# Conditioned per-sample channel mixing, then a top-2 LoRA expert layer with residual

A Trainium2 kernel in raw Bass, and a series of changes to it. Each change is traced through the code, then its result is given.

A small MLP and softmax give eight attention weights per sample; PE combines them with the mixing kernels held in `mixk` to fill `agg`, while ScalarE and VectorE split the weights and left operands into high and low f32r parts. Base-weight group g is transposed by PE into `acc[g % 2]`, copied to `w_hi` by ScalarE and reduced to its remainder in `w_lo` by VectorE, with `w_tr`, `w_hi_set` and `w_lo_set` counting the halves. GpSimd handles pieces 2 and 3 of `mixk` and the LoRA remainders, and SP issues the loads. The main loop runs over 64 tiles of two samples: PE mixes the next tile while it multiplies the current one, VectorE routes the top two experts, and the up-projection is added into the same PSUM banks before the residual. All order between engines comes from explicit semaphore counts.

## The reference

~~~python
import numpy as np
import jax
import jax.numpy as jnp
def _softmax(x, axis=-1):
    return jax.nn.softmax(x, axis=axis)
def _gelu(x):
    return jax.nn.gelu(x, approximate=True)
def _silu(x):
    return jax.nn.silu(x)
def _sigmoid(x):
    return jax.nn.sigmoid(x)
def _layernorm(x, axis=-1, eps=1e-05):
    m = jnp.mean(x, axis=axis, keepdims=True)
    v = jnp.var(x, axis=axis, keepdims=True)
    return (x - m) / jnp.sqrt(v + eps)
def _scatter_add(tgt, idx, src, axis=0):
    return tgt.at[idx].add(src)
def _segment_sum(src, seg, n):
    return jax.ops.segment_sum(src, seg, n)
kernel_name = 'mk_adaln_ffn_d1_seqx_r4_8b305b'
def setup_inputs(seed: int=0):
    np.random.seed(seed)
    _w = jnp.asarray
    def _rec_inputs():
        import jax
        import jax.numpy as jnp
        _rk = jax.random.key(seed)
        x = -0.000125 + 0.9999 * jax.random.normal(jax.random.fold_in(_rk, 1), (128, 64, 1024), jnp.float32)
        _lenS = 64 - jax.random.randint(jax.random.fold_in(_rk, 7), (128,), 0, max(1, 64 // 4) + 1, jnp.int32)
        _lenS2 = 64 - jax.random.randint(jax.random.fold_in(_rk, 8), (128,), 0, max(1, 64 // 4) + 1, jnp.int32)
        cond_128 = 0.0061147 + 1.02565 * jax.random.normal(jax.random.fold_in(_rk, 11), (128, 128), jnp.float32)
        return (x, cond_128)
    x, cond_128 = _rec_inputs()
    def _L0_cond_setup():
        import jax, jax.numpy as jnp
        import numpy as np
        K = 8
        T = 1.0
        D_EMBD = 128
        IN_C = 64
        OUT_C = 64
        BS = 32
        H = 1024
        HID = 128
        key = jax.random.key(seed)
        ks = jax.random.split(key, 10)
        s = lambda fan_in: 1.0 / np.sqrt(fan_in)
        return {'x': jax.random.normal(ks[0], (BS, IN_C, H), dtype=jnp.float32), 'embedding': jax.random.normal(ks[1], (BS, D_EMBD), dtype=jnp.float32), 'W0': jax.random.normal(ks[2], (D_EMBD, HID), dtype=jnp.float32) * s(D_EMBD), 'b0': jnp.zeros((HID,), dtype=jnp.float32), 'W1': jax.random.normal(ks[3], (HID, HID), dtype=jnp.float32) * s(HID), 'b1': jnp.zeros((HID,), dtype=jnp.float32), 'W2': jax.random.normal(ks[4], (HID, K), dtype=jnp.float32) * s(HID), 'b2': jnp.zeros((K,), dtype=jnp.float32), 'weight': jax.random.normal(ks[5], (K, OUT_C, IN_C, 1), dtype=jnp.float32) * s(IN_C), 'bias_k': jax.random.normal(ks[6], (K, OUT_C), dtype=jnp.float32) * 0.1}
    _L0_cond_all = _L0_cond_setup()
    _L0_cond_in = {k: v for k, v in _L0_cond_all.items() if k in ('W0', 'b0', 'W1', 'b1', 'W2', 'b2', 'weight', 'bias_k')}
    del _L0_cond_all
    def _L0_ffn_setup():
        import jax, jax.numpy as jnp
        import numpy as np
        R = 16
        ALPHA = 32
        SCALING = ALPHA / R
        E = 8
        TOP_K = 2
        key = jax.random.key(seed)
        ks = jax.random.split(key, 5)
        B, S, D = (4, 512, 1024)
        x = jax.random.normal(ks[0], (B, S, D), dtype=jnp.float32)
        base_W = jax.random.normal(ks[1], (D, D), dtype=jnp.float32) * 0.02
        router_W = jax.random.normal(ks[2], (E, D), dtype=jnp.float32) * 0.02
        lora_A = jax.random.normal(ks[3], (E, D, R), dtype=jnp.float32) * 0.02
        lora_B = jax.random.normal(ks[4], (E, R, D), dtype=jnp.float32) * 0.02
        return {'x': x, 'base_W': base_W, 'router_W': router_W, 'lora_A': lora_A, 'lora_B': lora_B}
    _L0_ffn_all = _L0_ffn_setup()
    _L0_ffn_in = {k: v for k, v in _L0_ffn_all.items() if k in ('base_W', 'router_W', 'lora_A', 'lora_B')}
    del _L0_ffn_all
    return {'x': x, 'cond_128': cond_128, 'L0_cond_W0': _L0_cond_in['W0'], 'L0_cond_b0': _L0_cond_in['b0'], 'L0_cond_W1': _L0_cond_in['W1'], 'L0_cond_b1': _L0_cond_in['b1'], 'L0_cond_W2': _L0_cond_in['W2'], 'L0_cond_b2': _L0_cond_in['b2'], 'L0_cond_weight': _L0_cond_in['weight'], 'L0_cond_bias_k': _L0_cond_in['bias_k'], 'L0_ffn_base_W': _L0_ffn_in['base_W'], 'L0_ffn_router_W': _L0_ffn_in['router_W'], 'L0_ffn_lora_A': _L0_ffn_in['lora_A'], 'L0_ffn_lora_B': _L0_ffn_in['lora_B']}
def reference(x, cond_128, L0_cond_W0, L0_cond_b0, L0_cond_W1, L0_cond_b1, L0_cond_W2, L0_cond_b2, L0_cond_weight, L0_cond_bias_k, L0_ffn_base_W, L0_ffn_router_W, L0_ffn_lora_A, L0_ffn_lora_B):
    import jax
    import jax.numpy as jnp
    def _L0_cond_ref(x, embedding, W0, b0, W1, b1, W2, b2, weight, bias_k):
        import jax, jax.numpy as jnp
        import numpy as np
        K = 8
        T = 1.0
        D_EMBD = 128
        IN_C = 64
        OUT_C = 64
        BS = 32
        H = 1024
        HID = 128
        h = jax.nn.gelu(embedding @ W0 + b0, approximate=False)
        h = jax.nn.gelu(h @ W1 + b1, approximate=False)
        att = jax.nn.softmax((h @ W2 + b2) / T, axis=-1)
        agg_w = jnp.einsum('bk,koi->boi', att, weight[..., 0])
        agg_b = att @ bias_k
        out = jnp.einsum('boi,bih->boh', agg_w, x) + agg_b[:, :, None]
        return out
    def _L0_ffn_ref(x, base_W, router_W, lora_A, lora_B):
        import jax, jax.numpy as jnp
        import numpy as np
        R = 16
        ALPHA = 32
        SCALING = ALPHA / R
        E = 8
        TOP_K = 2
        base = jnp.einsum('bsd,od->bso', x, base_W)
        logits = jnp.einsum('bsd,ed->bse', x, router_W)
        probs = jax.nn.softmax(logits.astype(jnp.float32), axis=-1)
        top_vals, top_idx = jax.lax.top_k(probs, TOP_K)
        rw = top_vals / jnp.sum(top_vals, axis=-1, keepdims=True)
        w_dense = jnp.sum(jax.nn.one_hot(top_idx, E, dtype=rw.dtype) * rw[..., None], axis=-2).astype(x.dtype)
        mid = jnp.einsum('bsd,edr->bser', x, lora_A)
        mid = mid * w_dense[..., None]
        inc = jnp.einsum('bser,erd->bsd', mid, lora_B)
        return base + inc * SCALING
    x = x + _L0_ffn_ref(_L0_cond_ref(x, cond_128, L0_cond_W0, L0_cond_b0, L0_cond_W1, L0_cond_b1, L0_cond_W2, L0_cond_b2, L0_cond_weight, L0_cond_bias_k), L0_ffn_base_W, L0_ffn_router_W, L0_ffn_lora_A, L0_ffn_lora_B)
    return x
_drawn_inputs = setup_inputs
def setup_inputs(seed=0):
    import zlib
    import numpy as np
    out = dict(_drawn_inputs(seed))
    spreads = {'L0_cond_b0': (0.0, 0.789), 'L0_cond_b1': (0.0, 0.468), 'L0_cond_b2': (0.0, 0.448)}
    factors = {}
    for name, (base, spread) in spreads.items():
        noise = np.random.default_rng([zlib.crc32(name.encode()), seed]).standard_normal(out[name].shape)
        drawn = base * np.exp(spread * noise) if base else spread * noise
        out[name] = jnp.asarray(drawn.astype(out[name].dtype))
    for name, factor in factors.items():
        out[name] = (out[name] * factor).astype(out[name].dtype)
    return out
~~~

## The kernel

This version passes the check below.

~~~python
import concourse.bass as bass
from concourse import mybir
from contextlib import ExitStack
def adaln_ffn_kernel(nc, x, cond, w0, b0, w1, b1, w2, b2, weight, bias_k, base_w, router_w, lora_a, lora_b, out):
    f32, f32r = mybir.dt.float32, mybir.dt.float32r
    ALU, ACT, AX = mybir.AluOpType, mybir.ActivationFunctionType, mybir.AxisListType
    B, C, D = x.shape
    P = 128
    PAR = P // C
    NT = B // PAR
    NC = D // P
    K = weight.shape[0]
    E, _, R = lora_a.shape
    ER = E * R
    NW = D + ER + E
    GW = -(-NW // 3 // 4) * 4
    GROUPS = [(0, GW), (GW, 2 * GW), (2 * GW, NW)]
    SIDE = D - 2 * GW
    SCALING = 32 / 16
    BANK = 512
    HALF = NC // 2
    XR = 4
    TOP = 2
    OG = BANK // B
    NA = C // PAR // OG
    Q = 32
    W_AFTER_AGG = {n: n + 1 for n in range(1, D // P - 2)}
    MK = 4
    x_t = x.rearrange("(t b) c d -> t (b c) d", b=PAR)
    out_t = out.rearrange("(t b) c d -> t (b c) d", b=PAR)
    bias_dram = nc.dram_tensor("bias_rows", [NT, PAR * C], f32)
    ctx = ExitStack()
    with ctx:
        def sb(name, shape, dt=f32):
            return ctx.enter_context(nc.sbuf_tensor(name, shape, dt))
        def sem(name):
            return ctx.enter_context(nc.semaphore(name))
        w_hi = sb("w_hi", [P, NC, NW], f32r)
        w_lo = sb("w_lo", [P, NC, NW], f32r)
        lb_hi = sb("lb_hi", [ER, D], f32r)
        lb_lo = sb("lb_lo", [ER, D], f32r)
        agg = sb("agg", [P, NT, C])
        x_sb = sb("x_sb", [P, XR, D])
        bias_sb = sb("bias_sb", [P, XR, P])
        mix_w = sb("mix_w", [P, XR, P])
        y_sum = sb("y_sum", [P, 2, BANK])
        y_hi = sb("y_hi", [P, 2, D], f32r)
        y_lo = sb("y_lo", [P, 2, D], f32r)
        out_sb = sb("out_sb", [P, 2, D])
        logits = sb("logits", [P, E])
        neg_max = sb("neg_max", [P, 1])
        beats = sb("beats", [P, E, 2 * E])
        ties = sb("ties", [P, E, E])
        earlier = sb("earlier", [P, E, E])
        rank = sb("rank", [P, E])
        chosen = sb("chosen", [P, E])
        exps = sb("exps", [P, E])
        picked = sb("picked", [P, E])
        total = sb("total", [P, 1])
        inv_total = sb("inv_total", [P, 1])
        gate = sb("gate", [P, E])
        mid = sb("mid", [P, ER])
        mid_hi = sb("mid_hi", [ER, P], f32r)
        mid_lo = sb("mid_lo", [ER, P], f32r)
        w_stage = sb("w_stage", [P, D // P, D])
        la_raw = sb("la_raw", [P, NC, E, R])
        lb_raw = out_sb[:, 0, :]
        rw_raw = out_sb[0:E, 1, :]
        mixk_raw = x_sb[:, :, :].rearrange("p s d -> p (s d)")
        mixk = sb("mixk", [P, C * C], f32r)
        att_rep = sb("att_rep", [P, P])
        att_parts = sb("att_parts", [P, B], f32r)
        ident = sb("ident", [P, P])
        warm = sb("warm", [P, 1])
        cond_sb = sb("cond_sb", [P, P])
        cond_t = sb("cond_t", [P, P])
        w0_sb, w1_sb = sb("w0_sb", [P, P]), sb("w1_sb", [P, P])
        w2_sb = sb("w2_sb", [P, K])
        b0_sb, b1_sb = sb("b0_sb", [P, 1]), sb("b1_sb", [P, 1])
        b2_sb = sb("b2_sb", [P, K])
        h1, h2 = sb("h1", [P, P]), sb("h2", [P, P])
        att = sb("att", [P, K])
        att_nm = sb("att_nm", [P, 1])
        att_sum = sb("att_sum", [P, 1])
        att_t = sb("att_t", [K, B])
        bk_sb = sb("bk_sb", [K, C])
        bias_rows = sb("bias_rows_sb", [B, C])
        acc = [[ctx.enter_context(nc.psum_tensor(f"acc{s}{h}", [P, BANK], f32)) for h in range(3)] for s in range(2)]
        y_ps = [ctx.enter_context(nc.psum_tensor(f"y_ps{h}", [P, BANK], f32)) for h in range(2)]
        side = [acc[s][2] for s in range(2)]
        MID = slice(SIDE, SIDE + ER)
        mid_ps = y_ps[1][:, 0:P]
        cond_in, mix_in, bk_in, rw_in, la_in, lb_in = (sem(n) for n in (
            "cond_in", "mix_in", "bk_in", "rw_in", "la_in", "lb_in"))
        mlp_in = [sem(f"mlp_in{n}") for n in range(3)]
        w_in = [sem(f"w_in{s}") for s in range(D // P)]
        zeros_set, consts_set = sem("zeros_set"), sem("consts_set")
        cond_on_pe, cond_t_ready = sem("cond_on_pe"), sem("cond_t_ready")
        mlp_mm, mlp_act, att_step, att_exp = sem("mlp_mm"), sem("mlp_act"), sem("att_step"), sem("att_exp")
        att_tr, att_t_ready, bias_mm, bias_ready, bias_out = (sem(n) for n in (
            "att_tr", "att_t_ready", "bias_mm", "bias_ready", "bias_out"))
        w_tr, w_hi_set, w_lo_set = sem("w_tr"), sem("w_hi_set"), sem("w_lo_set")
        rw_tr, rw_hi_set, rw_lo_set = sem("rw_tr"), sem("rw_hi_set"), sem("rw_lo_set")
        la_hi_set, la_lo_set, lb_hi_set, lb_lo_set = (sem(n) for n in (
            "la_hi_set", "la_lo_set", "lb_hi_set", "lb_lo_set"))
        mixk_zero, mixk_hi_set, mixk_set, mixk_hi_pool, mixk_pool, att_hi_set, att_lo_set = (sem(n) for n in (
            "mixk_zero", "mixk_hi_set", "mixk_set", "mixk_hi_pool", "mixk_pool", "att_hi_set", "att_lo_set"))
        agg_mm, agg_act, agg_dve = sem("agg_mm"), sem("agg_act"), sem("agg_dve")
        x_in = [sem(f"x_in{s}") for s in range(XR)]
        mix_w_in = [sem(f"mix_w_in{s}") for s in range(XR)]
        MIX_W = 16 * (PAR + 1)
        mixed, y_sum_ready, y_hi_ready, y_lo_ready = (sem(n) for n in (
            "mixed", "y_sum_ready", "y_hi_ready", "y_lo_ready"))
        main_done, route_step, exps_ready, mid_tr, mid_hi_ready, mid_lo_ready = (sem(n) for n in (
            "main_done", "route_step", "exps_ready", "mid_tr", "mid_hi_ready", "mid_lo_ready"))
        up_done, out_ready = sem("up_done"), sem("out_ready")
        out_stored = [sem(f"out_stored{s}") for s in range(2)]
        ROUTE = 12
        def from_tile(t, n):
            return t >= n if isinstance(t, int) else True
        def before_tile(t, n):
            return t < n if isinstance(t, int) else True
        def over_tiles(eng, body):
            for t in range(XR):
                body(t, t)
            with eng.Fori(1, NT // XR - 1) as i:
                for k in range(XR):
                    body(i * XR + k, k)
            for t in range(NT - XR, NT):
                body(t, t % XR)
        def mixk_piece(m):
            return slice(m * C * C // MK, (m + 1) * C * C // MK)
        def agg_out(eng, n):
            eng.wait_ge(agg_act, PAR * (n + (n + 1) // 2))
            if n > 1:
                eng.wait_ge(agg_dve, PAR * (n // 2))
        def take_agg(copy, n, o, taken):
            for b in range(PAR):
                src = y_ps[n % 2][o * C:(o + 1) * C, :].rearrange("i (j t b) -> i b t j", j=OG, b=PAR)
                dst = agg[b * C:(b + 1) * C, :, :].rearrange("i t (n j o) -> i n o t j", j=OG, o=PAR)
                copy(dst[:, n, o, :, :], src[:, b, :, :]).then_inc(taken, 1)
        block = ctx.enter_context(nc.Block())
        @block.sync
        def _(sp):
            sp.dma_start(cond_sb[:, :], cond).then_inc(cond_in, 16)
            sp.dma_start(w0_sb[:, :], w0).then_inc(mlp_in[0], 16)
            sp.dma_start(b0_sb[:, :], b0.rearrange("(p a) -> p a", a=1)).then_inc(mlp_in[0], 16)
            sp.dma_start(w1_sb[:, :], w1).then_inc(mlp_in[1], 16)
            sp.dma_start(b1_sb[:, :], b1.rearrange("(p a) -> p a", a=1)).then_inc(mlp_in[1], 16)
            sp.dma_start(w2_sb[:, :], w2).then_inc(mlp_in[2], 16)
            sp.dma_start(b2_sb[:, :], b2.partition_broadcast(P)).then_inc(mlp_in[2], 16)
            sp.dma_start(bk_sb[:, :], bias_k).then_inc(bk_in, 16)
            for g in range(D // P):
                sp.dma_start(w_stage[:, g, :], base_w[g * P:(g + 1) * P, :]).then_inc(w_in[g], 16)
                if g == 0:
                    sp.wait_ge(mixk_zero, 2)
                    for q in range(P // Q):
                        sp.dma_start(mixk_raw[q * Q:q * Q + K, :],
                                     weight.rearrange("k o i a -> k (o i a)")).then_inc(mix_in, 16)
            sp.dma_start(rw_raw[:, :], router_w).then_inc(rw_in, 16)
            for c in range(NC):
                sp.dma_start(la_raw[:, c, :, :],
                             lora_a[:, c * P:(c + 1) * P, :].rearrange("e p r -> p e r")).then_inc(la_in, 16)
            def mixing_weights(t, k):
                for b in range(PAR):
                    part = slice(b * C, (b + 1) * C)
                    sp.dma_start(mix_w[part, k, part], agg[part, t, :]).then_inc(mix_w_in[k], 16)
                sp.dma_start(bias_sb[:, k, :], bias_dram[t, :].partition_broadcast(P)).then_inc(mix_w_in[k], 16)
            def load(t, k):
                sp.wait_ge(out_ready, 3 * (t - XR) + 3)
                sp.dma_start(x_sb[:, k, :], x_t[t, :, :]).then_inc(x_in[k], 16)
                mixing_weights(t, k)
            sp.wait_ge(bias_ready, 1)
            sp.dma_start(bias_dram.rearrange("t (b c) -> (t b) c", b=PAR), bias_rows[:, :]).then_inc(bias_out, 16)
            sp.wait_ge(mixk_set, MK // 2)
            sp.wait_ge(mixk_pool, MK // 2)
            sp.dma_start(x_sb[:, 0, :], x_t[0, :, :]).then_inc(x_in[0], 16)
            sp.dma_start(lb_raw[:, :], lora_b.rearrange("e r d -> (e r) d")).then_inc(lb_in, 16)
            sp.wait_ge(bias_out, 16)
            sp.dma_start(bias_sb[:, 0, :], bias_dram[0, :].partition_broadcast(P)).then_inc(mix_w_in[0], 16)
            agg_out(sp, NA)
            sp.wait_ge(zeros_set, 4)
            for k in range(1, XR):
                sp.dma_start(x_sb[:, k, :], x_t[k, :, :]).then_inc(x_in[k], 16)
                mixing_weights(k, k)
            with sp.Fori(1, NT // XR) as i:
                for k in range(XR):
                    load(i * XR + k, k)
        @block.gpsimd
        def _(pool):
            nc.gpsimd.memset(ident[:, :], 0.0).then_inc(zeros_set, 1)
            nc.gpsimd.memset(earlier[:, :, :], 1.0).then_inc(zeros_set, 1)
            pool.wait_ge(zeros_set, 2)
            nc.gpsimd.affine_select(out=ident[:, :], in_=ident[:, :], compare_op=ALU.not_equal, fill=1.0,
                                    base=0, pattern=[[-1, P]], channel_multiplier=1).then_inc(consts_set, 1)
            nc.gpsimd.affine_select(out=earlier[:, :, :], in_=earlier[:, :, :], compare_op=ALU.is_gt, fill=0.0,
                                    base=0, pattern=[[1, E], [-1, E]], channel_multiplier=0).then_inc(consts_set, 1)
            nc.gpsimd.memset(mixk_raw[:, C * C // 2:], 0.0).then_inc(mixk_zero, 1)
            nc.gpsimd.memset(att_rep[:, :], 0.0).then_inc(zeros_set, 1)
            nc.gpsimd.memset(mix_w[:, :, :], 0.0).then_inc(zeros_set, 1)
            pool.wait_ge(mix_in, 16 * P // Q)
            for m in range(MK // 2, MK):
                cols = mixk_piece(m)
                if m > MK // 2:
                    pool.wait_ge(mixk_pool, m - MK // 2)
                nc.gpsimd.tensor_copy(mixk[:, cols], mixk_raw[:, cols]).then_inc(mixk_hi_pool, 1)
                pool.wait_ge(mixk_hi_pool, m - MK // 2 + 1)
                nc.gpsimd.tensor_tensor(mixk[2 * Q:, cols], mixk_raw[2 * Q:, cols], mixk[2 * Q:, cols].bitcast(f32),
                                        ALU.subtract).then_inc(mixk_pool, 1)
            pool.wait_ge(mixk_pool, MK // 2)
            pool.wait_ge(la_hi_set, 1)
            nc.gpsimd.tensor_tensor(w_lo[:, :, D:D + ER], la_raw[:, :, :, :].rearrange("p c e r -> p c (e r)"),
                                    w_hi[:, :, D:D + ER].bitcast(f32), ALU.subtract).then_inc(la_lo_set, 1)
            pool.wait_ge(lb_in, 16)
            nc.gpsimd.tensor_copy(lb_hi[:, :], lb_raw[:, :]).then_inc(lb_hi_set, 1)
            pool.wait_ge(lb_hi_set, 1)
            nc.gpsimd.tensor_tensor(lb_lo[:, :], lb_raw[:, :], lb_hi[:, :].bitcast(f32),
                                    ALU.subtract).then_inc(lb_lo_set, 1)
        @block.tensor
        def _(pe):
            def transpose_w(g):
                pe.wait_ge(w_in[g], 16)
                for h in range(2):
                    if g >= 2:
                        pe.wait_ge(w_lo_set, 2 * (g - 2) + h + 1)
                    for j in range(HALF):
                        c = h * HALF + j
                        last = nc.tensor.transpose(acc[g % 2][h][:, j * P:(j + 1) * P],
                                                   w_stage[:, g, c * P:(c + 1) * P], ident[:, :])
                    last.then_inc(w_tr, 1)
            def mixing_kernels(n):
                m = n * MK // NA
                if m < MK // 2:
                    pe.wait_ge(mixk_set, m + 1)
                else:
                    pe.wait_ge(mixk_pool, m - MK // 2 + 1)
                if n >= 2:
                    agg_out(pe, n - 1)
                for j in range(OG):
                    o = (OG * n + j) * PAR * C
                    last = nc.tensor.matmul(y_ps[n % 2][:, j * B:(j + 1) * B], mixk[:, o:o + PAR * C],
                                            att_parts[:, :], start=True, stop=True)
                last.then_inc(agg_mm, 1)
            pe.wait_ge(consts_set, 2)
            pe.wait_ge(cond_in, 16)
            nc.tensor.transpose(side[0][:, 0:P], cond_sb[:, :], ident[:, :]).then_inc(cond_on_pe, 1)
            pe.wait_ge(cond_t_ready, 1)
            pe.wait_ge(mlp_in[0], 32)
            nc.tensor.matmul(side[1][:, 0:P], w0_sb[:, :], cond_t[:, :], start=True, stop=True).then_inc(mlp_mm, 1)
            pe.wait_ge(mlp_act, 1)
            pe.wait_ge(mlp_in[1], 32)
            nc.tensor.matmul(side[0][:, 0:P], w1_sb[:, :], h1[:, :], start=True, stop=True).then_inc(mlp_mm, 1)
            pe.wait_ge(mlp_act, 2)
            pe.wait_ge(mlp_in[2], 32)
            nc.tensor.matmul(side[1][:, 0:K], h2[:, :], w2_sb[:, :], start=True, stop=True).then_inc(mlp_mm, 1)
            transpose_w(0)
            pe.wait_ge(att_step, 4)
            nc.tensor.transpose(side[0][:, 0:B], att_rep[:, :], ident[:, :]).then_inc(att_tr, 1)
            transpose_w(1)
            pe.wait_ge(bk_in, 16)
            pe.wait_ge(att_t_ready, 1)
            pe.wait_ge(att_lo_set, 2)
            nc.tensor.matmul(side[0][:, 0:C], att_t[:, :], bk_sb[:, :], start=True, stop=True).then_inc(bias_mm, 1)
            for n in range(NA):
                mixing_kernels(n)
                if n in W_AFTER_AGG:
                    transpose_w(W_AFTER_AGG[n])
            pe.wait_ge(rw_in, 16)
            for c in range(NC):
                last = nc.tensor.transpose(side[1][:, c * E:(c + 1) * E], rw_raw[:, c * P:(c + 1) * P],
                                           ident[0:E, 0:E])
            last.then_inc(rw_tr, 1)
            def mix_chunk(t, k, c):
                h, j = c // HALF, c % HALF
                if c == 0:
                    pe.wait_ge(x_in[k], (t - k) * (16 // XR) + 16)
                    pe.wait_ge(mix_w_in[k], (t - k) * (MIX_W // XR) + MIX_W)
                if j == 0:
                    if isinstance(t, int) and t == 0:
                        agg_out(pe, NA)
                    else:
                        pe.wait_ge(y_sum_ready, 2 * (t - 1) + h + 1)
                    if h == 1 and from_tile(t, 2):
                        pe.wait_ge(mid_hi_ready, t - 1)
                        pe.wait_ge(mid_lo_ready, t - 1)
                last = nc.tensor.matmul(y_ps[h][:, j * P:(j + 1) * P], x_sb[:, k, c * P:(c + 1) * P], mix_w[:, k, :],
                                        start=True, stop=True)
                if j == HALF - 1:
                    last.then_inc(mixed, 1)
            def main_chunk(t, k, c):
                if c % HALF == 0:
                    pe.wait_ge(y_hi_ready, 2 * t + c // HALF + 1)
                    pe.wait_ge(y_lo_ready, 2 * t + c // HALF + 1)
                if c == 0 and from_tile(t, 2):
                    pe.wait_ge(out_ready, 3 * (t - 2) + 3)
                last = main_products(k, c, range(3))
                if c == NC - 1:
                    last.then_inc(main_done, 1)
            def main_products(k, c, groups):
                s = k % 2
                for y, w, first, final in ((y_hi, w_hi, True, False), (y_hi, w_lo, False, False),
                                           (y_lo, w_hi, False, True)):
                    for g in groups:
                        a, z = GROUPS[g]
                        last = nc.tensor.matmul(acc[s][g][:, 0:z - a], y[:, s, c * P:(c + 1) * P], w[:, c, a:z],
                                                start=(c == 0 and first), stop=(c == NC - 1 and final))
                return last
            def transpose_mid(t, k):
                pe.wait_ge(route_step, ROUTE * t + ROUTE)
                pe.wait_ge(y_sum_ready, 2 * min(t + 1, NT - 1) + 2 if isinstance(t, int) else 2 * t + 4)
                nc.tensor.transpose(mid_ps, mid[:, :], ident[:, :]).then_inc(mid_tr, 1)
            def up(t, k):
                pe.wait_ge(mid_hi_ready, t + 1)
                pe.wait_ge(mid_lo_ready, t + 1)
                if isinstance(t, int) and t == 0:
                    pe.wait_ge(lb_lo_set, 1)
                for g in range(3):
                    up_group(k, g)
            def up_group(k, g):
                a, z = GROUPS[g][0], min(GROUPS[g][1], D)
                for m, w, final in ((mid_hi, lb_hi, False), (mid_hi, lb_lo, False), (mid_lo, lb_hi, True)):
                    last = nc.tensor.matmul(acc[k % 2][g][:, 0:z - a], m[:, :], w[:, a:z], start=False, stop=final,
                                            skip_group_check=True)
                last.then_inc(up_done, 1)
            for c in range(NC):
                mix_chunk(0, 0, c)
            transpose_w(D // P - 1)
            pe.wait_ge(w_hi_set, 2 * NC)
            pe.wait_ge(w_lo_set, 2 * NC)
            pe.wait_ge(rw_hi_set, 1)
            pe.wait_ge(rw_lo_set, 1)
            pe.wait_ge(la_lo_set, 1)
            def tile(t, k):
                if isinstance(t, int) and t == NT - 1:
                    return last_tile(t, k)
                for c in range(NC):
                    main_chunk(t, k, c)
                    mix_chunk(t + 1, (k + 1) % XR, c)
                    if c == 2 and from_tile(t, 1):
                        transpose_mid(t - 1, (k - 1) % XR)
                    if c == 4 and from_tile(t, 1):
                        up(t - 1, (k - 1) % XR)
            def last_tile(t, k):
                pe.wait_ge(out_ready, 3 * (t - 2) + 3)
                first, second = range(HALF), range(HALF, NC)
                for g, chunks in ((2, first), (1, first), (2, second), (1, second), (0, first), (0, second)):
                    if g == 2:
                        pe.wait_ge(y_hi_ready, 2 * t + chunks[0] // HALF + 1)
                        pe.wait_ge(y_lo_ready, 2 * t + chunks[0] // HALF + 1)
                    for c in chunks:
                        last = main_products(k, c, (g,))
                    if (g, chunks) == (1, first):
                        transpose_mid(t - 1, (k - 1) % XR)
                    if (g, chunks) == (2, second):
                        last.then_inc(main_done, 1)
                        up(t - 1, (k - 1) % XR)
                    if (g, chunks) == (0, first):
                        transpose_mid(t, k)
                pe.wait_ge(mid_hi_ready, t + 1)
                pe.wait_ge(mid_lo_ready, t + 1)
                for g in (2, 1, 0):
                    up_group(k, g)
            over_tiles(pe, tile)
        @block.scalar
        def _(act):
            nc.scalar.activation(warm[:, :], nc.const_aps.tensor(0.0, (P, 1)), ACT.Gelu)
            def take_w(g):
                for h in range(2):
                    act.wait_ge(w_tr, 2 * g + h + 1)
                    nc.scalar.activation(w_hi[:, h * HALF:(h + 1) * HALF, g * P:(g + 1) * P],
                                         acc[g % 2][h][:, :].rearrange("p (c n) -> p c n", c=HALF),
                                         ACT.Copy).then_inc(w_hi_set, 1)
            act.wait_ge(mlp_mm, 1)
            nc.scalar.activation(h1[:, :], side[1][:, 0:P], ACT.Gelu, bias=b0_sb[:, :]).then_inc(mlp_act, 1)
            act.wait_ge(mlp_mm, 2)
            nc.scalar.activation(h2[:, :], side[0][:, 0:P], ACT.Gelu, bias=b1_sb[:, :]).then_inc(mlp_act, 1)
            nc.scalar.activation(warm[:, :], nc.const_aps.tensor(0.0, (P, 1)), ACT.Exp)
            act.wait_ge(att_step, 2)
            nc.scalar.activation(exps[:, :], att[:, :], ACT.Exp, bias=att_nm[:, :],
                                 accum_out=att_sum[:, :]).then_inc(att_exp, 1)
            def mixk_high(m):
                nc.scalar.activation(mixk[:, mixk_piece(m)], mixk_raw[:, mixk_piece(m)],
                                     ACT.Copy).then_inc(mixk_hi_set, 1)
            act.wait_ge(mix_in, 16 * P // Q)
            mixk_high(0)
            take_w(0)
            act.wait_ge(att_tr, 1)
            nc.scalar.activation(att_parts[:, :], side[0][:, 0:B], ACT.Copy).then_inc(att_hi_set, 1)
            mixk_high(1)
            take_w(1)
            for n in range(NA):
                act.wait_ge(agg_mm, n + 1)
                take_agg(nc.scalar.copy, n, 0, agg_act)
                if n % 2 == 0:
                    take_agg(nc.scalar.copy, n, 1, agg_act)
                if n in W_AFTER_AGG:
                    take_w(W_AFTER_AGG[n])
            agg_out(act, NA)
            act.wait_ge(zeros_set, 4)
            for b in range(PAR):
                part = slice(b * C, (b + 1) * C)
                nc.scalar.copy(mix_w[part, 0, part], agg[part, 0, :]).then_inc(mix_w_in[0], 16)
            act.wait_ge(la_in, 16 * NC)
            nc.scalar.activation(w_hi[:, :, D:D + ER], la_raw[:, :, :, :].rearrange("p c e r -> p c (e r)"),
                                 ACT.Copy).then_inc(la_hi_set, 1)
            act.wait_ge(rw_tr, 1)
            nc.scalar.activation(w_hi[:, :, D + ER:NW], side[1][:, 0:NC * E].rearrange("p (c e) -> p c e", c=NC),
                                 ACT.Copy).then_inc(rw_hi_set, 1)
            def split_y(t, k, h):
                act.wait_ge(y_sum_ready, 2 * t + h + 1)
                if from_tile(t, 2):
                    act.wait_ge(main_done, t - 1)
                nc.scalar.activation(y_hi[:, k % 2, h * BANK:(h + 1) * BANK], y_sum[:, h, :],
                                     ACT.Copy).then_inc(y_hi_ready, 1)
            def exponents(t, k):
                act.wait_ge(route_step, ROUTE * t + 2)
                nc.scalar.activation(exps[:, :], logits[:, :], ACT.Exp, bias=neg_max[:, :]).then_inc(exps_ready, 1)
            def split_mid(t, k):
                act.wait_ge(mid_tr, t + 1)
                if from_tile(t, 1):
                    act.wait_ge(up_done, 3 * t)
                nc.scalar.activation(mid_hi[:, :], mid_ps, ACT.Copy).then_inc(mid_hi_ready, 1)
            split_y(0, 0, 0)
            take_w(D // P - 1)
            def tile(t, k):
                if from_tile(t, 1):
                    exponents(t - 1, (k - 1) % XR)
                split_y(t, k, 1)
                if from_tile(t, 1):
                    split_mid(t - 1, (k - 1) % XR)
                if before_tile(t, NT - 1):
                    split_y(t + 1, (k + 1) % XR, 0)
                if isinstance(t, int) and t == NT - 1:
                    exponents(t, k)
                if from_tile(t, 1):
                    store(t - 1, (k - 1) % XR)
            def store(t, k):
                act.wait_ge(out_ready, 3 * t + 3)
                act.dma_start(out_t[t, :, :], out_sb[:, k % 2, :]).then_inc(out_stored[k % 2], 16)
            over_tiles(act, tile)
            split_mid(NT - 1, (NT - 1) % XR)
            for n, g in enumerate((2, 1, 0)):
                a, z = GROUPS[g][0], min(GROUPS[g][1], D)
                act.wait_ge(out_ready, 3 * (NT - 1) + n + 1)
                act.dma_start(out_t[NT - 1, :, a:z], out_sb[:, (NT - 1) % 2, a:z]).then_inc(out_stored[1], 16)
            act.wait_ge(out_stored[0], 16 * (NT // 2))
            act.wait_ge(out_stored[1], 16 * (NT // 2 - 1 + 3))
        @block.vector
        def _(dve):
            def take_w(g):
                for h in range(2):
                    dve.wait_ge(w_hi_set, 2 * g + h + 1)
                    w = (slice(None), slice(h * HALF, (h + 1) * HALF), slice(g * P, (g + 1) * P))
                    nc.vector.tensor_tensor(w_lo[w], acc[g % 2][h][:, :].rearrange("p (c n) -> p c n", c=HALF),
                                            w_hi[w].bitcast(f32), ALU.subtract).then_inc(w_lo_set, 1)
            nc.vector.memset(mixk_raw[:, :C * C // 2], 0.0).then_inc(mixk_zero, 1)
            dve.wait_ge(cond_on_pe, 1)
            nc.vector.tensor_copy(cond_t[:, :], side[0][:, 0:P]).then_inc(cond_t_ready, 1)
            dve.wait_ge(mlp_mm, 3)
            nc.vector.tensor_tensor(att[:, :], side[1][:, 0:K], b2_sb[:, :], ALU.add).then_inc(att_step, 1)
            dve.wait_ge(att_step, 1)
            nc.vector.tensor_reduce(att_nm[:, :], att[:, :], AX.X, ALU.max, negate=True).then_inc(att_step, 1)
            dve.wait_ge(att_exp, 1)
            nc.vector.reciprocal(att_sum[:, :], att_sum[:, :]).then_inc(att_step, 1)
            dve.wait_ge(att_step, 3)
            dve.wait_ge(zeros_set, 3)
            nc.vector.tensor_scalar(att_rep[:, :].rearrange("b (q k) -> b q k", k=Q)[:, :, 0:K],
                                    exps[:, :].unsqueeze(1).broadcast_to([B, P // Q, K]), att_sum[:, :], None,
                                    ALU.mult).then_inc(att_step, 1)
            def mixk_low(m):
                cols = mixk_piece(m)
                dve.wait_ge(mixk_hi_set, m + 1)
                nc.vector.tensor_tensor(mixk[2 * Q:, cols], mixk_raw[2 * Q:, cols], mixk[2 * Q:, cols].bitcast(f32),
                                        ALU.subtract).then_inc(mixk_set, 1)
            mixk_low(0)
            dve.wait_ge(att_hi_set, 1)
            nc.vector.tensor_copy(att_t[:, :], side[0][0:K, 0:B]).then_inc(att_t_ready, 1)
            for q in (1, 3):
                rows = slice(q * Q, (q + 1) * Q)
                nc.vector.tensor_tensor(att_parts[rows, :], side[0][rows, 0:B], att_parts[rows, :].bitcast(f32),
                                        ALU.subtract).then_inc(att_lo_set, 1)
            mixk_low(1)
            take_w(0)
            dve.wait_ge(bias_mm, 1)
            nc.vector.tensor_copy(bias_rows[:, :], side[0][:, 0:C]).then_inc(bias_ready, 1)
            take_w(1)
            for n in range(NA):
                if n % 2 == 1:
                    dve.wait_ge(agg_mm, n + 1)
                    take_agg(nc.vector.tensor_copy, n, 1, agg_dve)
                if n in W_AFTER_AGG:
                    take_w(W_AFTER_AGG[n])
            dve.wait_ge(rw_hi_set, 1)
            rw = (slice(None), slice(None), slice(D + ER, NW))
            nc.vector.tensor_tensor(w_lo[rw], side[1][:, 0:NC * E].rearrange("p (c e) -> p c e", c=NC),
                                    w_hi[rw].bitcast(f32), ALU.subtract).then_inc(rw_lo_set, 1)
            def add_bias(t, k, h):
                if h == 0:
                    dve.wait_ge(mix_w_in[k], (t - k) * (MIX_W // XR) + MIX_W)
                dve.wait_ge(mixed, 2 * t + h + 1)
                nc.vector.tensor_tensor(y_sum[:, h, :].rearrange("p (c r) -> p c r", c=HALF),
                                        y_ps[h][:, :].rearrange("p (c r) -> p c r", c=HALF),
                                        bias_sb[:, k, :].unsqueeze(1).broadcast_to([P, HALF, P]),
                                        ALU.add).then_inc(y_sum_ready, 1)
            def split_y(t, k, h):
                dve.wait_ge(y_hi_ready, 2 * t + h + 1)
                cols = slice(h * BANK, (h + 1) * BANK)
                nc.vector.tensor_tensor(y_lo[:, k % 2, cols], y_sum[:, h, :], y_hi[:, k % 2, cols].bitcast(f32),
                                        ALU.subtract).then_inc(y_lo_ready, 1)
            def route_logits(t, k):
                dve.wait_ge(main_done, t + 1)
                nc.vector.tensor_copy(logits[:, :], side[k % 2][:, SIDE + ER:SIDE + ER + E]).then_inc(route_step, 1)
                dve.wait_ge(route_step, ROUTE * t + 1)
                nc.vector.tensor_reduce(neg_max[:, :], logits[:, :], AX.X, ALU.max, negate=True).then_inc(route_step, 1)
            def route_choice(t, k):
                other = logits[:, :].unsqueeze(1).broadcast_to([P, E, E])
                own = logits[:, :].unsqueeze(2).broadcast_to([P, E, E])
                nc.vector.tensor_tensor(beats[:, :, 0:E], other, own, ALU.is_gt).then_inc(route_step, 1)
                nc.vector.tensor_tensor(ties[:, :, :], other, own, ALU.is_equal).then_inc(route_step, 1)
                dve.wait_ge(route_step, ROUTE * t + 4)
                nc.vector.tensor_tensor(beats[:, :, E:2 * E], ties[:, :, :], earlier[:, :, :],
                                        ALU.mult).then_inc(route_step, 1)
                dve.wait_ge(route_step, ROUTE * t + 5)
                nc.vector.tensor_reduce(rank[:, :], beats[:, :, :], AX.X, ALU.add).then_inc(route_step, 1)
                dve.wait_ge(route_step, ROUTE * t + 6)
                nc.vector.tensor_scalar(chosen[:, :], rank[:, :], float(TOP), None, ALU.is_lt).then_inc(route_step, 1)
            def route_weigh(t, k):
                dve.wait_ge(route_step, ROUTE * t + 7)
                dve.wait_ge(exps_ready, t + 1)
                nc.vector.tensor_tensor(picked[:, :], exps[:, :], chosen[:, :], ALU.mult).then_inc(route_step, 1)
                dve.wait_ge(route_step, ROUTE * t + 8)
                nc.vector.tensor_reduce(total[:, :], picked[:, :], AX.X, ALU.add).then_inc(route_step, 1)
                dve.wait_ge(route_step, ROUTE * t + 9)
                nc.vector.reciprocal(inv_total[:, :], total[:, :]).then_inc(route_step, 1)
                dve.wait_ge(route_step, ROUTE * t + 10)
                nc.vector.tensor_scalar(gate[:, :], picked[:, :], inv_total[:, :], SCALING,
                                        ALU.mult, ALU.mult).then_inc(route_step, 1)
                dve.wait_ge(route_step, ROUTE * t + 11)
                if from_tile(t, 1):
                    dve.wait_ge(mid_tr, t)
                nc.vector.tensor_tensor(mid[:, :].rearrange("p (e r) -> p e r", e=E),
                                        side[k % 2][:, MID].rearrange("p (e r) -> p e r", e=E),
                                        gate[:, :].unsqueeze(2).broadcast_to([P, E, R]),
                                        ALU.mult).then_inc(route_step, 1)
            def split_mid(t, k):
                dve.wait_ge(mid_hi_ready, t + 1)
                nc.vector.tensor_tensor(mid_lo[:, :], mid_ps, mid_hi[:, :].bitcast(f32),
                                        ALU.subtract).then_inc(mid_lo_ready, 1)
            def add_x(t, k, groups=(0, 1, 2)):
                if from_tile(t, 2):
                    dve.wait_ge(out_stored[k % 2], 8 * (t - k % 2))
                for n, g in enumerate(groups):
                    a, z = GROUPS[g][0], min(GROUPS[g][1], D)
                    dve.wait_ge(up_done, 3 * t + n + 1)
                    nc.vector.tensor_tensor(out_sb[:, k % 2, a:z], acc[k % 2][g][:, 0:z - a], x_sb[:, k, a:z],
                                            ALU.add).then_inc(out_ready, 1)
            add_bias(0, 0, 0)
            split_y(0, 0, 0)
            take_w(D // P - 1)
            def tile(t, k):
                if from_tile(t, 1):
                    route_logits(t - 1, (k - 1) % XR)
                add_bias(t, k, 1)
                if from_tile(t, 1):
                    route_choice(t - 1, (k - 1) % XR)
                    route_weigh(t - 1, (k - 1) % XR)
                split_y(t, k, 1)
                if from_tile(t, 1):
                    split_mid(t - 1, (k - 1) % XR)
                if before_tile(t, NT - 1):
                    add_bias(t + 1, (k + 1) % XR, 0)
                    split_y(t + 1, (k + 1) % XR, 0)
                if isinstance(t, int) and t == NT - 1:
                    route_logits(t, k)
                    route_choice(t, k)
                    route_weigh(t, k)
                if from_tile(t, 1):
                    add_x(t - 1, (k - 1) % XR)
            over_tiles(dve, tile)
            last = (NT - 1, (NT - 1) % XR)
            split_mid(*last)
            add_x(*last, groups=(2, 1, 0))
    return nc
_INS = ['x', 'cond_128', 'L0_cond_W0', 'L0_cond_b0', 'L0_cond_W1', 'L0_cond_b1', 'L0_cond_W2', 'L0_cond_b2',
        'L0_cond_weight', 'L0_cond_bias_k', 'L0_ffn_base_W', 'L0_ffn_router_W', 'L0_ffn_lora_A', 'L0_ffn_lora_B']
def kernel(**inputs):
    import numpy as np
    import concourse.bacc as bacc
    from concourse.bass_utils import run_bass_kernel_spmd
    nc = bacc.Bacc("TRN2", target_bir_lowering=False, num_devices=1)
    arrays, args = {}, []
    for name in _INS:
        a = np.ascontiguousarray(inputs[name])
        arrays[f"in_{name}"] = a
        args.append(nc.dram_tensor(f"in_{name}", a.shape, mybir.dt.from_np(a.dtype), kind="ExternalInput").ap())
    shape = inputs['x'].shape
    args.append(nc.dram_tensor("out", shape, mybir.dt.float32, kind="ExternalOutput").ap())
    adaln_ffn_kernel(nc, *args)
    r = run_bass_kernel_spmd(nc, [arrays], core_ids=[0])
    return r.results[0]["out"]
~~~

## The check

Each version is built for the chip and then run in the instruction-level simulator with its race detector on. The run must end, and the outputs must be finite and agree with the reference within bounds. A version can fail by a data race (a PSUM bank conflict among them), a semaphore race, a deadlock, NaN or inf, wrong values, a read of memory that it has not written, or a refusal by the build. The simulator fills memory that was never written with NaN and refuses most reads of bytes that still belong to an earlier tile.

## Change 1, to the kernel above

~~~diff
--- before.py
+++ after.py
@@ -24,7 +24,8 @@
     OG = BANK // B
     NA = C // PAR // OG
     Q = 32
-    W_AFTER_AGG = {n: n + 1 for n in range(1, D // P - 2)}
+    W_AFTER_AGG = {1: 2, 2: 3, 3: 4, 4: 5, 5: 6}
+    W_AFTER_ALL = range(2 + len(W_AFTER_AGG), D // P)
     MK = 4
     x_t = x.rearrange("(t b) c d -> t (b c) d", b=PAR)
     out_t = out.rearrange("(t b) c d -> t (b c) d", b=PAR)
@@ -208,6 +209,9 @@
                 nc.gpsimd.tensor_tensor(mixk[2 * Q:, cols], mixk_raw[2 * Q:, cols], mixk[2 * Q:, cols].bitcast(f32),
                                         ALU.subtract).then_inc(mixk_pool, 1)
             pool.wait_ge(mixk_pool, MK // 2)
+            pool.wait_ge(la_in, 16 * NC)
+            nc.gpsimd.tensor_copy(w_hi[:, :, D:D + ER],
+                                  la_raw[:, :, :, :].rearrange("p c e r -> p c (e r)")).then_inc(la_hi_set, 1)
             pool.wait_ge(la_hi_set, 1)
             nc.gpsimd.tensor_tensor(w_lo[:, :, D:D + ER], la_raw[:, :, :, :].rearrange("p c e r -> p c (e r)"),
                                     w_hi[:, :, D:D + ER].bitcast(f32), ALU.subtract).then_inc(la_lo_set, 1)
@@ -265,6 +269,8 @@
                 mixing_kernels(n)
                 if n in W_AFTER_AGG:
                     transpose_w(W_AFTER_AGG[n])
+            for g in W_AFTER_ALL:
+                transpose_w(g)
             pe.wait_ge(rw_in, 16)
             for c in range(NC):
                 last = nc.tensor.transpose(side[1][:, c * E:(c + 1) * E], rw_raw[:, c * P:(c + 1) * P],
@@ -291,6 +297,8 @@
                 if c % HALF == 0:
                     pe.wait_ge(y_hi_ready, 2 * t + c // HALF + 1)
                     pe.wait_ge(y_lo_ready, 2 * t + c // HALF + 1)
+                if isinstance(t, int) and t == 0 and c == HALF:
+                    pe.wait_ge(w_lo_set, 2 * NC)
                 if c == 0 and from_tile(t, 2):
                     pe.wait_ge(out_ready, 3 * (t - 2) + 3)
                 last = main_products(k, c, range(3))
@@ -324,9 +332,7 @@
                 last.then_inc(up_done, 1)
             for c in range(NC):
                 mix_chunk(0, 0, c)
-            transpose_w(D // P - 1)
-            pe.wait_ge(w_hi_set, 2 * NC)
-            pe.wait_ge(w_lo_set, 2 * NC)
+            pe.wait_ge(w_lo_set, 2 * NC - 1)
             pe.wait_ge(rw_hi_set, 1)
             pe.wait_ge(rw_lo_set, 1)
             pe.wait_ge(la_lo_set, 1)
@@ -400,9 +406,8 @@
             for b in range(PAR):
                 part = slice(b * C, (b + 1) * C)
                 nc.scalar.copy(mix_w[part, 0, part], agg[part, 0, :]).then_inc(mix_w_in[0], 16)
-            act.wait_ge(la_in, 16 * NC)
-            nc.scalar.activation(w_hi[:, :, D:D + ER], la_raw[:, :, :, :].rearrange("p c e r -> p c (e r)"),
-                                 ACT.Copy).then_inc(la_hi_set, 1)
+            for g in W_AFTER_ALL:
+                take_w(g)
             act.wait_ge(rw_tr, 1)
             nc.scalar.activation(w_hi[:, :, D + ER:NW], side[1][:, 0:NC * E].rearrange("p (c e) -> p c e", c=NC),
                                  ACT.Copy).then_inc(rw_hi_set, 1)
@@ -421,7 +426,6 @@
                     act.wait_ge(up_done, 3 * t)
                 nc.scalar.activation(mid_hi[:, :], mid_ps, ACT.Copy).then_inc(mid_hi_ready, 1)
             split_y(0, 0, 0)
-            take_w(D // P - 1)
             def tile(t, k):
                 if from_tile(t, 1):
                     exponents(t - 1, (k - 1) % XR)
@@ -490,6 +494,8 @@
                     take_agg(nc.vector.tensor_copy, n, 1, agg_dve)
                 if n in W_AFTER_AGG:
                     take_w(W_AFTER_AGG[n])
+            for g in W_AFTER_ALL:
+                take_w(g)
             dve.wait_ge(rw_hi_set, 1)
             rw = (slice(None), slice(None), slice(D + ER, NW))
             nc.vector.tensor_tensor(w_lo[rw], side[1][:, 0:NC * E].rearrange("p (c e) -> p c e", c=NC),
@@ -556,7 +562,6 @@
                                             ALU.add).then_inc(out_ready, 1)
             add_bias(0, 0, 0)
             split_y(0, 0, 0)
-            take_w(D // P - 1)
             def tile(t, k):
                 if from_tile(t, 1):
                     route_logits(t - 1, (k - 1) % XR)
~~~

The change moves the last base-weight group's transpose and split ahead of tile 0's mixing, hands the `lora_a` high copy to GpSimd, and divides PE's `w_lo_set` wait in two. Two things are to be checked: whether `w_lo_set` at `2 * NC - 1` covers every `w_hi` and `w_lo` chunk read before `c == HALF`, and whether `la_lo_set` still orders GpSimd's `w_hi` write before PE's reads.

`transpose_w` and both `take_w` functions take the groups in the order 0 to 7, two halves each, so the subtract of group g, half h makes increment `2 * g + h + 1` of `w_lo_set`. The Trainium skill's PSUM page calls VectorE's queue strict FIFO, and each subtract first waits for the same count of `w_hi_set`. At `2 * NC - 1` = 15 only group 7's half 1, chunks 4 to 7, is open. The base columns of chunks 0 to 3 stand complete in both tensors, the router columns stay behind `rw_hi_set` and `rw_lo_set`, and `pe.wait_ge(w_lo_set, 2 * NC)` comes before chunk 4. Group 6 left `acc[0]` at counts 13 and 14, and group 7 needs counts 11 and 12, given inside the loop.

GpSimd waits for `la_in` at 128, copies into `w_hi[:, :, D:D + ER]` and raises `la_hi_set` to 1. `pool.wait_ge(la_hi_set, 1)` holds the subtract until that copy has finished, and `la_lo_set` rises when the subtract finishes. PE's wait on `la_lo_set` therefore covers both writes. `pool.wait_ge(mixk_pool, MK // 2)` ahead of the copy keeps it clear of the last `mixk` subtract.

Verdict: it passes the check.

Result: the version passed the check.

## Change 2, to the kernel above

~~~diff
--- before.py
+++ after.py
@@ -201,8 +201,6 @@
             pool.wait_ge(mix_in, 16 * P // Q)
             for m in range(MK // 2, MK):
                 cols = mixk_piece(m)
-                if m > MK // 2:
-                    pool.wait_ge(mixk_pool, m - MK // 2)
                 nc.gpsimd.tensor_copy(mixk[:, cols], mixk_raw[:, cols]).then_inc(mixk_hi_pool, 1)
                 pool.wait_ge(mixk_hi_pool, m - MK // 2 + 1)
                 nc.gpsimd.tensor_tensor(mixk[2 * Q:, cols], mixk_raw[2 * Q:, cols], mixk[2 * Q:, cols].bitcast(f32),
~~~

The change removes GpSimd's wait on `mixk_pool` between the subtract of one `mixk` piece and the copy of the next. Two things are to be checked: whether the second piece's copy touches no bytes of `mixk` or `mixk_raw` that the first piece's subtract writes, and whether each count of `mixk_pool` still tells PE and SP which pieces are finished.

`mixk_piece(2)` is columns 2048 to 3071 and `mixk_piece(3)` columns 3072 to 4095 of `mixk` and `mixk_raw`. The first subtract stays in the former and the second copy in the latter, so they share no byte. Each subtract still raises `mixk_pool` by one when it finishes, so counts 1 and 2 name the two pieces for PE and SP.

What decides is which Q7 core serves which partitions. The subtract on `mixk[2 * Q:, cols]` has 64 partitions, dealt in sixteens from partition 64: core 0 reads 64 to 79, and cores 4 to 7 have no share. The copy has 128 partitions from 0, so core 4 reads 64 to 79.

The Trainium skill's GPSIMD Engine Reference states that consecutive Pool instructions are no barrier between cores. The last wait ahead of the copy is `pool.wait_ge(mixk_hi_pool, m - MK // 2 + 1)` with count 1, which the first copy met. Nothing holds core 4 while core 0 reads the same sixteen partitions: a data race between cores, although the columns differ.

Verdict: it fails with a data race.

Result: the version failed with a data race.

~~~text
RaceCondition: Serialization hazard (Pool instruction with Q7 core 0 reading SBUF partitions 64-79 then Pool instruction with Q7 core 4 reading SBUF partitions 64-79): the earlier instruction is Pool instruction #14 and engine Pool is only synchronized with Pool instructions through #13 when the current instruction issues; two Q7 cores both reading, or both writing, the same 16 SBUF partitions at the same time can corrupt data and hang the Pool engine (seen on trn2 hardware). Make the Pool engine wait for the earlier instruction's completion before it issues the current one.
Earlier instruction:
[cut]
~~~

## Change 3, to the kernel above

~~~diff
--- before.py
+++ after.py
@@ -157,10 +157,11 @@
                     for q in range(P // Q):
                         sp.dma_start(mixk_raw[q * Q:q * Q + K, :],
                                      weight.rearrange("k o i a -> k (o i a)")).then_inc(mix_in, 16)
-            sp.dma_start(rw_raw[:, :], router_w).then_inc(rw_in, 16)
             for c in range(NC):
                 sp.dma_start(la_raw[:, c, :, :],
                              lora_a[:, c * P:(c + 1) * P, :].rearrange("e p r -> p e r")).then_inc(la_in, 16)
+            sp.dma_start(lb_raw[:, :], lora_b.rearrange("e r d -> (e r) d")).then_inc(lb_in, 16)
+            sp.dma_start(rw_raw[:, :], router_w).then_inc(rw_in, 16)
             def mixing_weights(t, k):
                 for b in range(PAR):
                     part = slice(b * C, (b + 1) * C)
@@ -170,16 +171,14 @@
                 sp.wait_ge(out_ready, 3 * (t - XR) + 3)
                 sp.dma_start(x_sb[:, k, :], x_t[t, :, :]).then_inc(x_in[k], 16)
                 mixing_weights(t, k)
+            sp.wait_ge(mixk_set, MK)
+            sp.dma_start(x_sb[:, 0, :], x_t[0, :, :]).then_inc(x_in[0], 16)
             sp.wait_ge(bias_ready, 1)
             sp.dma_start(bias_dram.rearrange("t (b c) -> (t b) c", b=PAR), bias_rows[:, :]).then_inc(bias_out, 16)
-            sp.wait_ge(mixk_set, MK // 2)
-            sp.wait_ge(mixk_pool, MK // 2)
-            sp.dma_start(x_sb[:, 0, :], x_t[0, :, :]).then_inc(x_in[0], 16)
-            sp.dma_start(lb_raw[:, :], lora_b.rearrange("e r d -> (e r) d")).then_inc(lb_in, 16)
             sp.wait_ge(bias_out, 16)
-            sp.dma_start(bias_sb[:, 0, :], bias_dram[0, :].partition_broadcast(P)).then_inc(mix_w_in[0], 16)
             agg_out(sp, NA)
             sp.wait_ge(zeros_set, 4)
+            mixing_weights(0, 0)
             for k in range(1, XR):
                 sp.dma_start(x_sb[:, k, :], x_t[k, :, :]).then_inc(x_in[k], 16)
                 mixing_weights(k, k)
~~~

The change reorders the SP queue's startup loads, gates the first `x_sb` load on `mixk_set` alone, and has SP call `mixing_weights(0, 0)`. Two things are to be checked: whether the increments of `mixk_set` reach `MK` and cover all of `mixk_raw`, and whether `mix_w_in[0]`, counting every engine that fills slot 0, matches the `MIX_W` arithmetic of its waits.

The line that raises `mixk_set` is the subtract in `mixk_low(m)`, and VectorE calls `mixk_low(0)` and `mixk_low(1)`. Those cover columns 0 to 2047 of `mixk_raw`. GpSimd subtracts pieces 2 and 3 and raises `mixk_pool` for them. `mixk_set` therefore ends at 2, while `sp.wait_ge(mixk_set, MK)` asks for 4.

SP stops there, with the load of `x_sb` slot 0, the `bias_dram` store and every `mixing_weights` call behind it. PE reaches `mix_chunk(0, 0, 0)` and waits for `x_in[0]` at 16, which stays 0. VectorE stops in `add_bias(0, 0, 0)` at `mix_w_in[0]` >= 48, where ScalarE's two copies have given 32. ScalarE stops in `split_y(0, 0, 0)` on `y_sum_ready`, which VectorE owes. None of the four can move.

The second place holds another fault: `mixing_weights(0, 0)` adds 48 to ScalarE's 32, making 80 against `MIX_W` = 48, and writes the same `mix_w` bytes. It stands behind the blocked wait in SP's queue, so the deadlock is met first.

Verdict: it deadlocks.

Result: the version deadlocked.

~~~text
DeadlockException: Deadlock detected!
simulate(): machine quiescent with 13 timeline(s) still parked — deadlock:
  The program has branches, so an instruction said to be still to come may never run.
  Core 0: SP is stuck at I-84 (DMACopy, kernel.py:175): mixk_set (Sem142) is 2 and must be >= 4. Everything found on this core that adds to it has run; DVE I-2158 (TensorTensor, kernel.py:472) is the last in program order.
  Core 0: PL is stuck at I-2893 (EventSemaphore, just after kernel.py:216): barrier_Pool_Activation_PE_DVE_SP_gather (Sem96) is 0 and must be >= 4. ACT I-2884 (Drain, just after kernel.py:444) would add 1, but comes 121 instructions 
~~~

## Change 4, to the kernel above

~~~diff
--- before.py
+++ after.py
@@ -207,7 +207,6 @@
                 pool.wait_ge(mixk_hi_pool, m - MK // 2 + 1)
                 nc.gpsimd.tensor_tensor(mixk[2 * Q:, cols], mixk_raw[2 * Q:, cols], mixk[2 * Q:, cols].bitcast(f32),
                                         ALU.subtract).then_inc(mixk_pool, 1)
-            pool.wait_ge(mixk_pool, MK // 2)
             pool.wait_ge(la_hi_set, 1)
             nc.gpsimd.tensor_tensor(w_lo[:, :, D:D + ER], la_raw[:, :, :, :].rearrange("p c e r -> p c (e r)"),
                                     w_hi[:, :, D:D + ER].bitcast(f32), ALU.subtract).then_inc(la_lo_set, 1)
~~~

The change removes GpSimd's wait for both of its `mixk_pool` increments before it turns to the `lora_a` and `lora_b` remainders. Two things are to be checked: whether the later GpSimd instructions touch no bytes that the last `mixk` subtract reads or writes, and whether SP and PE wait on `mixk_pool` themselves before reusing `mixk_raw` or reading `mixk`.

The last `mixk` subtract reads `mixk_raw` and `mixk` and writes `mixk`. The GpSimd instructions after it read `la_raw`, `w_hi`, `lb_raw` and `lb_hi` and write `w_lo`, `lb_hi` and `lb_lo`, so no bytes meet. The cores need an order as well: the subtract starts at partition 64, the `lora_a` subtract at 0, so different Q7 cores serve partitions 64 to 127.

That order comes through `pool.wait_ge(la_hi_set, 1)`. ScalarE raises `la_hi_set` after its loop, which waits for `agg_mm` up to 8. PE gives increments 7 and 8 from `mixing_kernels(6)` and `mixing_kernels(7)`, where m = 3 and `pe.wait_ge(mixk_pool, m - MK // 2 + 1)` asks for 2. Both GpSimd subtracts have thus finished before `la_hi_set` is 1.

For reuse, SP holds `sp.wait_ge(mixk_pool, MK // 2)` before loading `x_sb` slot 0, and `agg_out(sp, NA)` before slots 1 to 3. PE's own wait guards its reads: count 1 for n = 4 and 5, count 2 for n = 6 and 7.

Verdict: it passes the check.

Result: the version passed the check.

## Change 5, on top of change 1

~~~diff
--- before.py
+++ after.py
@@ -24,7 +24,7 @@
     OG = BANK // B
     NA = C // PAR // OG
     Q = 32
-    W_AFTER_AGG = {1: 2, 2: 3, 3: 4, 4: 5, 5: 6}
+    W_AFTER_AGG = {1: 2, 2: 3, 3: 4, 4: 5}
     W_AFTER_ALL = range(2 + len(W_AFTER_AGG), D // P)
     MK = 4
     x_t = x.rearrange("(t b) c d -> t (b c) d", b=PAR)
~~~

The change takes base-weight group 6 out of `W_AFTER_AGG`, so groups 6 and 7 are both transposed and split after the mixing-kernel loop. Two things are to be checked: whether PE, ScalarE and VectorE still handle the groups in one order, so that the `w_tr`, `w_hi_set` and `w_lo_set` counts match, and whether group 6 has left `acc[0]` before tile 0's `main_products` writes it.

With four entries in `W_AFTER_AGG`, `W_AFTER_ALL` is `range(6, 8)`. PE, ScalarE and VectorE each handle groups 0 and 1, then 2 to 5 inside the loop, then 6 and 7 after it. Group g, half h is thus still increment `2 * g + h + 1` of `w_tr`, `w_hi_set` and `w_lo_set`. `transpose_w(6)` waits for `w_lo_set` at 9 and 10, group 4's halves, and `transpose_w(7)` for 11 and 12, group 5's. Both belong to loop steps n = 3 and n = 4, so neither transpose waits for a subtract that lies after the loop. ScalarE's `agg_out(act, NA)` needs `agg_dve` at 8, which VectorE reaches at n = 7, before its own `take_w(6)`.

Group 6 sits in `acc[0][0]` and `acc[0][1]`, and VectorE's subtracts, the last readers, make counts 13 and 14. Tile 0 has k = 0, so `main_products` writes `acc[0]`, behind `pe.wait_ge(w_lo_set, 2 * NC - 1)`, count 15. VectorE's queue is first in, first out, so both banks are free by then.

Verdict: it passes the check.

Result: the version passed the check.

## Change 6, to the kernel above

~~~diff
--- before.py
+++ after.py
@@ -291,6 +291,8 @@
                 if c % HALF == 0:
                     pe.wait_ge(y_hi_ready, 2 * t + c // HALF + 1)
                     pe.wait_ge(y_lo_ready, 2 * t + c // HALF + 1)
+                if isinstance(t, int) and t == 0 and c == HALF:
+                    pe.wait_ge(w_lo_set, 2 * NC)
                 if c == 0 and from_tile(t, 2):
                     pe.wait_ge(out_ready, 3 * (t - 2) + 3)
                 last = main_products(k, c, range(3))
@@ -322,11 +324,10 @@
                     last = nc.tensor.matmul(acc[k % 2][g][:, 0:z - a], m[:, :], w[:, a:z], start=False, stop=final,
                                             skip_group_check=True)
                 last.then_inc(up_done, 1)
+            transpose_w(D // P - 1)
             for c in range(NC):
                 mix_chunk(0, 0, c)
-            transpose_w(D // P - 1)
-            pe.wait_ge(w_hi_set, 2 * NC)
-            pe.wait_ge(w_lo_set, 2 * NC)
+            pe.wait_ge(w_lo_set, 2 * NC - 1)
             pe.wait_ge(rw_hi_set, 1)
             pe.wait_ge(rw_lo_set, 1)
             pe.wait_ge(la_lo_set, 1)
@@ -400,6 +401,7 @@
             for b in range(PAR):
                 part = slice(b * C, (b + 1) * C)
                 nc.scalar.copy(mix_w[part, 0, part], agg[part, 0, :]).then_inc(mix_w_in[0], 16)
+            take_w(D // P - 1)
             act.wait_ge(la_in, 16 * NC)
             nc.scalar.activation(w_hi[:, :, D:D + ER], la_raw[:, :, :, :].rearrange("p c e r -> p c (e r)"),
                                  ACT.Copy).then_inc(la_hi_set, 1)
@@ -421,7 +423,6 @@
                     act.wait_ge(up_done, 3 * t)
                 nc.scalar.activation(mid_hi[:, :], mid_ps, ACT.Copy).then_inc(mid_hi_ready, 1)
             split_y(0, 0, 0)
-            take_w(D // P - 1)
             def tile(t, k):
                 if from_tile(t, 1):
                     exponents(t - 1, (k - 1) % XR)
@@ -490,6 +491,7 @@
                     take_agg(nc.vector.tensor_copy, n, 1, agg_dve)
                 if n in W_AFTER_AGG:
                     take_w(W_AFTER_AGG[n])
+            take_w(D // P - 1)
             dve.wait_ge(rw_hi_set, 1)
             rw = (slice(None), slice(None), slice(D + ER, NW))
             nc.vector.tensor_tensor(w_lo[rw], side[1][:, 0:NC * E].rearrange("p (c e) -> p c e", c=NC),
@@ -556,7 +558,6 @@
                                             ALU.add).then_inc(out_ready, 1)
             add_bias(0, 0, 0)
             split_y(0, 0, 0)
-            take_w(D // P - 1)
             def tile(t, k):
                 if from_tile(t, 1):
                     route_logits(t - 1, (k - 1) % XR)
~~~

The change moves the last base-weight group's transpose and `take_w` ahead of tile 0's mixing and splits PE's wait for the weights between tile 0's two halves. Two things are to be checked: whether `w_lo_set` at `2 * NC - 1` covers all weights read before `c == HALF`, and whether the new orders of `transpose_w`, `take_w` and the router split on three engines leave no circular wait.

VectorE's subtract of group g, half h makes increment `2 * g + h + 1` of `w_lo_set`, in FIFO order and after the same count of `w_hi_set`. Count 15 leaves open only group 7's half 1, which is chunks 4 to 7. Before `c == HALF` PE reads chunks 0 to 3. Their base columns are covered by count 15, the `lora_a` columns by `la_lo_set` and the router columns by `rw_hi_set` and `rw_lo_set`. Count 16 is awaited at chunk 4.

PE issues the router transposes after `rw_in`, then `transpose_w(D // P - 1)`, which needs `w_lo_set` at 11 and 12 from group 5 inside the loop. ScalarE writes `mix_w` slot 0, then `take_w` finds `w_tr` at 15 and 16; its router copy follows, with `rw_tr` already raised. VectorE's `take_w` needs `w_hi_set` at 15 and 16, and its router subtract needs `rw_hi_set`, both given by ScalarE without waiting for VectorE's group 7. PE mixes tile 0 before it asks for these counts, so `add_bias(0, 0, 0)` is fed and no circle forms.

Verdict: it passes the check.

Result: the version passed the check.
